# A change to a kernel

A Trainium2 kernel in Tile. Each change is traced through the code before it is run; then its result is given, and at the end why.

## The reference

~~~python
import numpy as np
import jax
import jax.numpy as jnp
def _softmax(x, axis=-1):
    return jax.nn.softmax(x, axis=axis)
def _gelu(x):
    return jax.nn.gelu(x, approximate=True)
def _silu(x):
    return jax.nn.silu(x)
def _sigmoid(x):
    return jax.nn.sigmoid(x)
def _layernorm(x, axis=-1, eps=1e-5):
    m = jnp.mean(x, axis=axis, keepdims=True)
    v = jnp.var(x, axis=axis, keepdims=True)
    return (x - m) / jnp.sqrt(v + eps)
def _scatter_add(tgt, idx, src, axis=0):
    return tgt.at[idx].add(src)
def _segment_sum(src, seg, n):
    return jax.ops.segment_sum(src, seg, n)
kernel_name = 'mk_gnn_resnorm_d1_gnn_768_125b85'
def setup_inputs(seed: int = 0):
    np.random.seed(seed)
    _w = jnp.asarray
    def _rec_inputs():
        import jax
        import jax.numpy as jnp
        _gk = jax.random.key(seed)
        x = -0.000364 + 1 * jax.random.normal(jax.random.fold_in(_gk, 1), (10000, 768), jnp.float32)
        _s = jax.random.randint(jax.random.fold_in(_gk, 2), (80000,), 0, 10000, jnp.int32)
        _d = jax.random.randint(jax.random.fold_in(_gk, 3), (80000,), 0, 10000, jnp.int32)
        _loop = jnp.arange(10000, dtype=jnp.int32)
        src = jnp.concatenate([_s, _d, _loop])
        dst = jnp.concatenate([_d, _s, _loop])
        _o = jnp.argsort(dst, stable=True)
        src = src[_o]
        dst = dst[_o]
        return x, src, dst
    x, src, dst = _rec_inputs()
    def _L0_gnn_setup():
        import jax, jax.numpy as jnp
        import numpy as np
        N_NODES = 20000
        N_EDGES = 160000
        IN_DIM = 768
        HID = 256
        HEADS = 4
        OUT_DIM = 768
        LN_EPS = 1e-05
        def _add_self_loops(edge_index, n):
            loop = jnp.arange(n, dtype=edge_index.dtype)
            return jnp.concatenate([edge_index, jnp.stack([loop, loop])], axis=1)
        def gat_conv(x, edge_index, W, a_src, a_dst, bias, heads, out_ch, concat):
            n = x.shape[0]
            ei = _add_self_loops(edge_index, n)
            src, dst = (ei[0], ei[1])
            xl = (x @ W).reshape(n, heads, out_ch)
            alpha_src = jnp.einsum('nhc,hc->nh', xl, a_src)
            alpha_dst = jnp.einsum('nhc,hc->nh', xl, a_dst)
            e = jax.nn.leaky_relu(alpha_src[src] + alpha_dst[dst], 0.2)
            m = jax.ops.segment_max(e, dst, num_segments=n)
            e = jnp.exp(e - m[dst])
            s = jax.ops.segment_sum(e, dst, num_segments=n)
            alpha = e / (s[dst] + 1e-16)
            msg = xl[src] * alpha[:, :, None]
            out = jax.ops.segment_sum(msg, dst, num_segments=n)
            out = out.reshape(n, heads * out_ch) if concat else out.mean(axis=1)
            return out + bias
        def layer_norm(x, g, b):
            mu = jnp.mean(x, axis=-1, keepdims=True)
            var = jnp.var(x, axis=-1, keepdims=True)
            return (x - mu) * jax.lax.rsqrt(var + LN_EPS) * g + b
        key = jax.random.key(seed)
        ks = jax.random.split(key, 16)
        s = 0.02
        HC = HID * HEADS
        return {'x': jax.random.normal(ks[0], (N_NODES, IN_DIM), jnp.float32), 'edge_index': jax.random.randint(ks[1], (2, N_EDGES), 0, N_NODES, jnp.int64 if jax.config.jax_enable_x64 else jnp.int32), 'W1': jax.random.normal(ks[2], (IN_DIM, HC), jnp.float32) * s, 'a_src1': jax.random.normal(ks[3], (HEADS, HID), jnp.float32) * s, 'a_dst1': jax.random.normal(ks[4], (HEADS, HID), jnp.float32) * s, 'b1': jnp.zeros((HC,), jnp.float32), 'g1': jnp.ones((HC,), jnp.float32), 'be1': jnp.zeros((HC,), jnp.float32), 'Wr1': jax.random.normal(ks[5], (IN_DIM, HC), jnp.float32) * s, 'br1': jnp.zeros((HC,), jnp.float32), 'W2': jax.random.normal(ks[6], (HC, OUT_DIM), jnp.float32) * s, 'a_src2': jax.random.normal(ks[7], (1, OUT_DIM), jnp.float32) * s, 'a_dst2': jax.random.normal(ks[8], (1, OUT_DIM), jnp.float32) * s, 'b2': jnp.zeros((OUT_DIM,), jnp.float32), 'g2': jnp.ones((OUT_DIM,), jnp.float32), 'be2': jnp.zeros((OUT_DIM,), jnp.float32), 'Wr2': jax.random.normal(ks[9], (HC, OUT_DIM), jnp.float32) * s, 'br2': jnp.zeros((OUT_DIM,), jnp.float32)}
    _L0_gnn_all = _L0_gnn_setup()
    _L0_gnn_in = {k: v for k, v in _L0_gnn_all.items() if k in ('W1', 'a_src1', 'a_dst1', 'b1', 'g1', 'be1', 'Wr1', 'br1', 'W2', 'a_src2', 'a_dst2', 'b2', 'g2', 'be2', 'Wr2', 'br2', )}
    del _L0_gnn_all
    return {
        "x": x,
        "src": src,
        "dst": dst,
        "L0_gnn_W1": _L0_gnn_in["W1"],
        "L0_gnn_a_src1": _L0_gnn_in["a_src1"],
        "L0_gnn_a_dst1": _L0_gnn_in["a_dst1"],
        "L0_gnn_b1": _L0_gnn_in["b1"],
        "L0_gnn_g1": _L0_gnn_in["g1"],
        "L0_gnn_be1": _L0_gnn_in["be1"],
        "L0_gnn_Wr1": _L0_gnn_in["Wr1"],
        "L0_gnn_br1": _L0_gnn_in["br1"],
        "L0_gnn_W2": _L0_gnn_in["W2"],
        "L0_gnn_a_src2": _L0_gnn_in["a_src2"],
        "L0_gnn_a_dst2": _L0_gnn_in["a_dst2"],
        "L0_gnn_b2": _L0_gnn_in["b2"],
        "L0_gnn_g2": _L0_gnn_in["g2"],
        "L0_gnn_be2": _L0_gnn_in["be2"],
        "L0_gnn_Wr2": _L0_gnn_in["Wr2"],
        "L0_gnn_br2": _L0_gnn_in["br2"],
    }
def reference(x, src, dst, L0_gnn_W1, L0_gnn_a_src1, L0_gnn_a_dst1, L0_gnn_b1, L0_gnn_g1, L0_gnn_be1, L0_gnn_Wr1, L0_gnn_br1, L0_gnn_W2, L0_gnn_a_src2, L0_gnn_a_dst2, L0_gnn_b2, L0_gnn_g2, L0_gnn_be2, L0_gnn_Wr2, L0_gnn_br2):
    import jax
    import jax.numpy as jnp
    def _L0_gnn_ref(x, edge_index, W1, a_src1, a_dst1, b1, g1, be1, Wr1, br1, W2, a_src2, a_dst2, b2, g2, be2, Wr2, br2):
        import jax, jax.numpy as jnp
        import numpy as np
        N_NODES = 20000
        N_EDGES = 160000
        IN_DIM = 768
        HID = 256
        HEADS = 4
        OUT_DIM = 768
        LN_EPS = 1e-05
        def _add_self_loops(edge_index, n):
            loop = jnp.arange(n, dtype=edge_index.dtype)
            return jnp.concatenate([edge_index, jnp.stack([loop, loop])], axis=1)
        def gat_conv(x, edge_index, W, a_src, a_dst, bias, heads, out_ch, concat):
            n = x.shape[0]
            ei = _add_self_loops(edge_index, n)
            src, dst = (ei[0], ei[1])
            xl = (x @ W).reshape(n, heads, out_ch)
            alpha_src = jnp.einsum('nhc,hc->nh', xl, a_src)
            alpha_dst = jnp.einsum('nhc,hc->nh', xl, a_dst)
            e = jax.nn.leaky_relu(alpha_src[src] + alpha_dst[dst], 0.2)
            m = jax.ops.segment_max(e, dst, num_segments=n)
            e = jnp.exp(e - m[dst])
            s = jax.ops.segment_sum(e, dst, num_segments=n)
            alpha = e / (s[dst] + 1e-16)
            msg = xl[src] * alpha[:, :, None]
            out = jax.ops.segment_sum(msg, dst, num_segments=n)
            out = out.reshape(n, heads * out_ch) if concat else out.mean(axis=1)
            return out + bias
        def layer_norm(x, g, b):
            mu = jnp.mean(x, axis=-1, keepdims=True)
            var = jnp.var(x, axis=-1, keepdims=True)
            return (x - mu) * jax.lax.rsqrt(var + LN_EPS) * g + b
        h0 = x
        h = gat_conv(x, edge_index, W1, a_src1, a_dst1, b1, HEADS, HID, True)
        h = layer_norm(h, g1, be1)
        h = jax.nn.relu(h)
        h = h + (h0 @ Wr1 + br1)
        h1 = h
        h = gat_conv(h, edge_index, W2, a_src2, a_dst2, b2, 1, OUT_DIM, False)
        h = layer_norm(h, g2, be2)
        h = h + (h1 @ Wr2 + br2)
        return h
    edge_index = jnp.stack([src, dst])
    x = _layernorm(x + _L0_gnn_ref(x, edge_index, L0_gnn_W1, L0_gnn_a_src1, L0_gnn_a_dst1, L0_gnn_b1, L0_gnn_g1, L0_gnn_be1, L0_gnn_Wr1, L0_gnn_br1, L0_gnn_W2, L0_gnn_a_src2, L0_gnn_a_dst2, L0_gnn_b2, L0_gnn_g2, L0_gnn_be2, L0_gnn_Wr2, L0_gnn_br2), axis=-1)
    return x
~~~

## The kernel

This version passes the check below. Parts that the changes do not touch are left out, as marked.

~~~python
import itertools
import math
from contextlib import ExitStack, contextmanager
import concourse.bass as bass
import concourse.tile as tile
from concourse import mybir
from concourse._compat import with_exitstack
from concourse.bass import ds
from concourse.masks import make_identity
F32 = mybir.dt.float32
I32 = mybir.dt.int32
BF16 = mybir.dt.bfloat16
AF = mybir.ActivationFunctionType
OP = mybir.AluOpType
AX = mybir.AxisListType
P = 128
BANK = 512
# ... lines 18 to 25 left out
G = 4
RING1 = 29
RING2 = 41
LEAD = 3
QUAD = 32
# ... lines 31 to 50 left out
def gnn_kernel(ctx, tc, x, x_cols, src, dst, src_col, dst_col, W1, a_src1, a_dst1, b1, g1, be1, Wr1, br1,
# ... lines 52 to 56 left out
    C1, C2 = H1 * DH1, H2 * DH2
    R1, R2 = C1 + 2 * H1 + 1, C2 + 2 * H2
    NT = -(-N // P)
    NP = NT * P
    NCH = src_col.shape[1]
    NA = dst.shape[0] // (P * P)
    CAPS = slot_counts(N, n_edges)
    SLOTS = CAPS
    TURNS = list(range(NT - 1, -1, -2))
    TURNS += sorted(set(range(NT)) - set(TURNS))
    FIRST, TOTAL = [0] * NT, 0
    for t in TURNS:
        FIRST[t], TOTAL = TOTAL, TOTAL + SLOTS[t]
    WAVES = [(n - 1) // G for n in SLOTS]
    SINGLE = sum(n - G * w for n, w in zip(SLOTS, WAVES))
    COLUMN, ALONE, WAVE = [0] * TOTAL, [0] * NT, [0] * NT
    a = w = 0
    for t in TURNS:
        ALONE[t], WAVE[t], u = a, w, SLOTS[t] - G * WAVES[t]
# ... lines 76 to 78 left out
    PSUM = bass.MemoryType.PSUM
    K0, K1 = D0 // P, C1 // P
# ... lines 81 to 88 left out
    consts = ctx.enter_context(tc.tile_pool(name="consts", bufs=1))
    ps_big = ps_tr = None
    @contextmanager
    def psum_for_products():
        nonlocal ps_big, ps_tr
        with tc.tile_pool(name="ps_big", bufs=2, space=PSUM) as ps_big, \
                tc.tile_pool(name="ps_tr", bufs=2, space=PSUM) as ps_tr:
            yield
    ident = consts.tile([P, P], F32, name="ident")
# ... lines 98 to 103 left out
    slots = consts.tile([P, TOTAL], I32, name="slots")
    order = consts.tile([P, NT], I32, name="order")
    loops = consts.tile([P, NT], F32, name="loops")
    fits = consts.tile([1, 1], I32, name="fits")
    lift = consts.tile([P, 1], F32, name="lift")
# ... lines 109 to 131 left out
        p = (pool or ps_big).tile([P, 2 * BANK], F32, name="big")
# ... lines 133 to 158 left out
    def prepare():
        with tc.tile_pool(name="prep", bufs=1, side="right") as pool, \
                tc.tile_pool(name="prep2", bufs=2, side="right") as pool2:
# ... lines 162 to 175 left out
            last = pool.tile([P, NA], F32, name="last")
# ... lines 177 to 183 left out
            NB = NT + 1
# ... lines 185 to 189 left out
            at = pool.tile([P, NB], I32, name="at")
# ... lines 191 to 232 left out
            before = pool.tile([P, NT + 1, D], BF16, name="before")
# ... lines 234 to 376 left out
    def divided(small, h_, acc, total, bias, heads, dh):
        inv = small.tile([P, heads], F32, name="inv")
# ... lines 379 to 387 left out
    class Ring:
        def __init__(self, pool, table, row, size, own, index, more=0):
            self.table, self.size, self.own, self.issued, self.index = table, size, own, 0, index
            self.row = row
            self.rows = pool.tile([P, size, row + more], F32, name="ring")
        def fetch(self, upto):
            for q in range(self.issued, min(upto, TOTAL)):
                if q in self.own:
                    nc.sync.dma_start(self.slot(q)[:, :self.row],
                                      self.table[self.own[q] * P:(self.own[q] + 1) * P, :])
                elif q < self.size or self.own:
                    gather(self.slot(q)[:, :self.row], self.table[:, :], self.index(q))
                else:
                    gather(self.slot(q)[:, :self.row], self.table[:, :], self.index(q), bounds_check=NP - 1,
                           oob_is_err=False)
                self.issued = q + 1
        def slot(self, q):
            return self.rows[:, q % self.size, :]
        def parts(self, lo, hi):
# ... lines 407 to 411 left out
    def logits(small, ring, lo, hi, ad, heads, c, top=None):
# ... lines 413 to 437 left out
    def doubled(e, t):
        nc.vector.tensor_scalar(e[:, 0], e[:, 0], loops[:, TURNS[t]:TURNS[t] + 1], None, op0=OP.mult)
    def multiply(row, e, dh):
        for h in range(e.shape[1]):
            s = slice(h * dh, (h + 1) * dh)
            nc.scalar.activation(row[:, s], row[:, s], AF.Copy, scale=e[:, h:h + 1])
    def weigh(acc, row, e, dh, shared=False):
        if shared:
            c = e.shape[1] * dh
            nc.vector.tensor_add(acc[:, :c], acc[:, :c], row[:, :c])
            return
        for h in range(e.shape[1]):
            s = slice(h * dh, (h + 1) * dh)
            nc.vector.scalar_tensor_tensor(acc[:, s], row[:, s], e[:, h:h + 1], acc[:, s],
                                           op0=OP.mult, op1=OP.add)
    def attend_parts(small, ring, acc, h_, ad, bias, heads, dh, t, summed):
        c = heads * dh
        groups = -(-SLOTS[t] * 2 // ring.size)
        cuts = [FIRST[t] + SLOTS[t] * g // groups for g in range(groups + 1)]
        top = total = None
        nc.vector.memset(acc[:, :c], 0.0)
        for lo, hi in zip(cuts, cuts[1:]):
            e, new = logits(small, ring, lo, hi, ad, heads, c, top)
            if lo == FIRST[t]:
                doubled(e, t)
            part = small.tile([P, heads], F32, name="part")
            nc.vector.reduce_sum(part, e.rearrange("p k h -> p h k"), axis=AX.X)
            if top is not None:
                fade = small.tile([P, heads], F32, name="fade")
                nc.vector.tensor_sub(fade, top, new)
                nc.scalar.activation(fade, fade, AF.Exp)
                for h in range(heads):
                    s = slice(h * dh, (h + 1) * dh)
                    nc.vector.tensor_scalar(acc[:, s], acc[:, s], fade[:, h:h + 1], None, op0=OP.mult)
                nc.vector.tensor_mul(fade, total, fade)
                nc.vector.tensor_add(part, part, fade)
            top, total = new, part
            sums, m = summed(lo, e)
            for q in range(lo + m, hi):
                shared = q >= lo + m + (hi - lo - m) // 3
                if shared:
                    multiply(ring.slot(q), e[:, q - lo], dh)
                weigh(acc, ring.slot(q), e[:, q - lo], dh, shared=shared)
            nc.vector.tensor_add(acc[:, :c], acc[:, :c], sums[:, :c])
            ring.fetch(hi + ring.size)
# ... lines 483 to 485 left out
    def deviation(small, parts):
        st = small.tile([P, len(parts), 6], F32, name="st")
        for j, a in enumerate(parts):
# ... lines 489 to 494 left out
    def scaled(to, parts, mean_and_deviation, g, b):
        mean, inv = mean_and_deviation
        c = 0
        for a in parts:
            d = c + a.shape[1]
            nc.vector.scalar_tensor_tensor(to[:, c:d], a, mean, g[:, c:d], op0=OP.subtract, op1=OP.mult)
            c = d
        nc.vector.reciprocal(inv, inv)
        nc.vector.scalar_tensor_tensor(to, to, inv, b, op0=OP.mult, op1=OP.add)
    def load(s, w):
        nc.sync.dma_start(s[:, :, :w.shape[1]], w.rearrange("(k p) n -> p k n", p=P))
    def spread_br1(pool, name):
        to = pool.tile([P, K1, P], F32, name=name)
        nc.vector.tensor_copy(to, br1_c[:, :, None].to_broadcast([P, K1, P]))
        return to
    wp = ctx.enter_context(tc.tile_pool(name="wp", bufs=1, side="right"))
    w2, wr1 = (wp.tile([P, k, n], F32, name=s) for s, k, n in (("w2", K1, R2), ("wr1", K0, C1)))
    with tc.tile_pool(name="w1", bufs=1) as w1p, tc.tile_pool(name="l1", bufs=2) as io, \
# ... lines 513 to 515 left out
        def load_x(t):
            if t < NT:
                xTs[t] = io.tile([P, K0, P], F32, name="xT", bufs=3)
# ... lines 519 to 528 left out
        nc.scalar.dma_start(table2[NP:NP + 1, :], none[:, C1 - C2:C1 + 2 * H2])
        b1_b = w1p.tile([P, R1], F32, name="none")[:, :C1]
        nc.scalar.dma_start(b1_b, bass.AP(tensor=b1.tensor, offset=b1.offset, ap=[[0, P], [1, C1]]))
        def weight_steps():
            with nc.allow_non_contiguous_dma(reason="1024 numbers"):
                nc.scalar.dma_start(br1_c, br1.rearrange("(k p) -> p k", p=P))
            yield
            yield
            brT = spread_br1(w1p, "brT")
            load(w2, W2)
            for i, a in enumerate((a_dst2, a_src2)):
                vec = spread(w1p, a, "a2")
                for k in range(K1):
                    yield
                    m = io.tile([P, C1], F32, name="scr")[:, :C2]
                    nc.vector.tensor_mul(m, w2[:, k, :C2], vec)
                    nc.scalar.activation(m, m, AF.Copy, accum_out=w2[:, k, C2 + i:C2 + i + 1])
            load(wr1, Wr1)
            yield
            q = product(brT, w2, R2)
            row = io.tile([P, R1], F32, name="row")
            nc.scalar.copy(row[:, :R2], q[:, :R2])
            nc.vector.tensor_add(lift, row[:, C2:C2 + 1], row[:, C2 + 1:R2])
            nc.scalar.dma_start(shift, row[0:1, :C2])
        steps = itertools.zip_longest(prepare(), weight_steps())
        for t in range(NT):
            p = product(xTs.pop(t), w1, C1)
            row = io.tile([P, R1], F32, name="row")
            nc.scalar.copy(row[:, :C1], p[:, :C1])
            for i, vec in enumerate((ad_b, as_b)):
                m = io.tile([P, C1], F32, name="scr")
                nc.vector.tensor_mul(m, p[:, :C1], vec)
                for h in range(H1):
                    s = slice(h * DH1, (h + 1) * DH1)
                    nc.scalar.activation(m[:, s], m[:, s], AF.Copy,
                                         accum_out=row[:, C1 + i * H1 + h:C1 + i * H1 + h + 1])
            nc.gpsimd.tensor_add(row[:, :C1], row[:, :C1], b1_b)
            load_x(t + 2)
            nc.sync.dma_start(table1[t * P:(t + 1) * P, :R1 - 1], row[:, :R1 - 1])
            next(steps, None)
        for _ in steps:
            pass
    SLOTS, FIRST, WAVES, ALONE, WAVE = ([v[t] for t in TURNS] for v in (SLOTS, FIRST, WAVES, ALONE, WAVE))
    def nodes(t):
        return order[:, TURNS[t]:TURNS[t] + 1]
    def ordered_layer1():
        with tc.tile_pool(name="b1", bufs=1) as pool, tc.tile_pool(name="small1", bufs=2) as small, \
                tc.tile_pool(name="ps_acc1", bufs=2, space=PSUM) as ps_acc, \
                tc.tile_pool(name="ps_h1", bufs=2, space=PSUM) as ps_half, \
                tc.tile_pool(name="ps_r1", bufs=1, space=PSUM) as ps_r, tc.manual_schedule():
            ring = Ring(pool, table1, R1, RING1, {}, lambda q: slots[:, COLUMN[q]:COLUMN[q] + 1])
            def fetch_x(t):
                xt = pool.tile([P, D0], F32, name="xt")
                gather(xt, x[:, :], nodes(t))
                return xt
            def halves(to, a):
                moves, per = [], BANK // P
                for j in range(0, to.shape[1], per):
                    m = min(per, to.shape[1] - j)
                    p = ps_half.tile([P, BANK], F32, name="half").rearrange("p (k n) -> p k n", n=P)
                    for i in range(m):
                        nc.tensor.transpose(p[:, i, :], a[:, (j + i) * P:(j + i + 1) * P], ident)
                    moves.append(lambda j=j, m=m, p=p: nc.scalar.copy(to[:, j:j + m, :], p[:, :m, :]))
                return moves
            def from_x(t):
                xT = pool.tile([P, K0, P], F32, name="xT")
                moves = halves(xT, xt)
                nc.sync.dma_start(x_d[t], xt)
                return xT, moves
            xt = fetch_x(0)
            ring.fetch(RING1)
            g1_b, be1_b = (spread(pool, v, n) for v, n in ((g1, "g1"), (be1, "be1")))
            def on_pe(t):
                return min(max(SLOTS[t] // 2 - 5, 1), ON_PE1, SLOTS[t])
            def summed(acc, diagonals, e, q, lo, hi, m):
                for k in range(lo, hi):
                    for i in range(H1):
                        nc.scalar.activation(diagonals[:, k * H1 + i, :], ident, AF.Copy,
                                             scale=e[:, k, i:i + 1])
                for k in range(lo, hi):
                    for i in range(H1):
                        c, d = i * DH1, (i + 1) * DH1
                        nc.tensor.matmul(acc[:, c:d], diagonals[:, k * H1 + i, :], ring.slot(q + k)[:, c:d],
                                         start=(k == 0 and c % BANK == 0),
                                         stop=(k == m - 1 and (d % BANK == 0 or d == C1)),
                                         skip_group_check=True)
            def weights_of(t):
                n, m = SLOTS[t], on_pe(t)
                e, _ = logits(small, ring, FIRST[t], FIRST[t] + n, ring.slot(FIRST[t])[:, C1:C1 + H1], H1, C1)
                yield e
                normalised(small, e, H1, t)
                acc = ps_acc.tile([P, 2 * BANK], F32, name="acc")
                diagonals = pool.tile([P, ON_PE1 * H1, P], F32, name="diagonals")
                for lo, hi in ((0, min(m, 2)), (min(m, 2), m)):
                    summed(acc, diagonals, e, FIRST[t], lo, hi, m)
                    yield acc
            def shared(t, k):
                return (k - on_pe(t)) % SHARE > 0
            last = None
            full = None
            ready = []
            ahead = iter(())
            def store(t):
                nonlocal full
                row = pool.tile([P, R2], F32, name="row")
                for c, q in full:
                    nc.scalar.copy(row[:, c:c + q.shape[1]], q)
                full = None
                nc.sync.dma_start(table2[TURNS[t] * P:(TURNS[t] + 1) * P, :], row)
# ... lines 638 to 641 left out
            for t in range(NT + 1):
                live, events = t < NT, []
                n = SLOTS[t] if live else 0
                first = done = on_pe(t) if live else 0
                whole = live and n <= ring.size
# ... lines 647 to 649 left out
                def multiplied(upto):
                    nonlocal done
                    while whole and done < min(upto, n):
                        if shared(t, done):
                            multiply(ring.slot(FIRST[t] + done), e[:, done], DH1)
# ... lines 655 to 657 left out
                if last:
                    r_before, means = last
                    stats = deviation(small, pieces(means[:, :C1], BANK))
                for _ in ahead:
                    pass
                if full is not None:
# ... lines 664 to 668 left out
                if last:
                    h = pool.tile([P, C1], F32, name="h")
                    scaled(h, [means[:, :C1]], stats, g1_b, be1_b)
                    nc.vector.scalar_tensor_tensor(h, h, 0.0, r_before[:, :C1], op0=OP.max, op1=OP.add)
# ... lines 673 to 675 left out
                if last:
                    hT = pool.tile([P, K1, P], F32, name="hT")
                    events = [(first + j, move) for j, move in enumerate(halves(hT, h))]
                if live and t:
                    r = product(xT, wr1, C1, ps_r)
                def to_layer2():
                    nonlocal full
                    nc.sync.dma_start(h1_d[t - 1], hT.rearrange("p k n -> p (k n)"))
                    full = []
                    for c in range(0, R2, BANK):
                        q = ps_half.tile([P, BANK], F32, name="half")[:, :min(BANK, R2 - c)]
                        for j in range(K1):
                            nc.tensor.matmul(q, hT[:, j, :], w2[:, j, c:c + q.shape[1]],
                                             start=(j == 0), stop=(j == K1 - 1))
                        full.append((c, q))
                if last:
                    events.append((first + 2, to_layer2))
                def next_x():
                    nonlocal xt
                    xt = fetch_x(t + 1)
                if t + 1 < NT:
                    events.append((first + 2, next_x))
                def due(k):
                    while events and events[0][0] <= k:
                        events.pop(0)[1]()
                if live and not whole:
                    due(n)
                    sums, acc = (ps_acc.tile([P, 2 * BANK], F32, name="acc") for _ in range(2))
                    ad = small.tile([P, H1], F32, name="ad")
                    nc.vector.tensor_copy(ad, ring.slot(FIRST[t])[:, C1:C1 + H1])
                    def some(q, e):
                        m = min(ON_PE1, e.shape[1])
                        diagonals = pool.tile([P, ON_PE1 * H1, P], F32, name="diagonals")
                        summed(sums, diagonals, e, q, 0, m, m)
                        return sums, m
                    h = pool.tile([P, C1], F32, name="h")
                    attend_parts(small, ring, h, acc, ad, None, H1, DH1, t, some)
                ready = []
                ahead = iter(())
                if whole and t + 1 < NT and SLOTS[t + 1] + LEAD <= ring.size:
                    ahead = weights_of(t + 1)
                for k in range(n if whole else 0):
                    multiplied(k + 1 + LEAD)
                    if n - LEAD <= k < n - LEAD + 2:
                        ready += itertools.islice(ahead, 1)
                    if k >= first:
                        weigh(acc, ring.slot(FIRST[t] + k), e[:, k], DH1, shared=shared(t, k))
                    ring.fetch(FIRST[t] + k + 1 + ring.size)
                    due(k)
                due(DEGREES)
                ready += itertools.islice(ahead, max(2 - len(ready), 0))
                last = None
                if live:
                    last = r, acc
            store(NT - 1)
    def ordered_layer2():
        nonlocal ps_big
        with tc.tile_pool(name="b2", bufs=1) as pool, tc.tile_pool(name="small2", bufs=2) as small, \
                tc.tile_pool(name="ps_acc2", bufs=2, space=PSUM) as ps_acc, \
                tc.tile_pool(name="ps_q2", bufs=2, space=PSUM) as ps_big, tc.manual_schedule():
            wr2 = wr1.rearrange("p k n -> p (k n)")[:, :K1 * C2].rearrange("p (k n) -> p k n", n=C2)
            load(wr2, Wr2)
            parts = pieces(w2.rearrange("p k n -> p (k n)")[:, :6 * C1], C1)
            QUADS = [slice(g * QUAD, (g + 1) * QUAD) for g in range(G)]
            wide = pool.tile([P, (TOTAL - SINGLE) // G, G], I32, name="wide")
            narrow = slots[:, SINGLE:].rearrange("p (j s) -> p j s", s=G)
            for s, to in enumerate(QUADS):
                for g, come in enumerate(QUADS):
# ... lines 744 to 754 stand in the diff
            rest, flat = full, ring.rows.rearrange("p k n -> p (k n)")
            def at_end(n):
                nonlocal rest
                rest -= n
                return flat[:, rest:rest + n]
            brT = at_end(C1).rearrange("p (k n) -> p k n", n=P)
            nc.vector.tensor_copy(brT, br1_c[:, :, None].to_broadcast([P, K1, P]))
            firsts = [(at_end(C1), at_end(D0)) for _ in range(min(2, NT))][::-1]
            whole = rest // (R2 + 1)
            assert SLOTS[0] <= whole and NT > 1
            nc.vector.memset(ring.rows[:, :whole, R2], 1.0)
            def fetch_x(t):
                hT, xt = firsts[t] if t < 2 else (parts[t % 2], parts[2 + t % 2][:, :D0])
                nc.sync.dma_start(hT, h1_d[t])
                nc.sync.dma_start(xt, x_d[t])
                return hT.rearrange("p (k n) -> p k n", n=P), xt
            ins = {0: fetch_x(0)}
            ring.fetch(whole)
            adds = [parts[4][:, :C2], parts[5][:, :C2]]
            for to, v in zip(adds, (shift, br2)):
                nc.sync.dma_start(to, bass.AP(tensor=v.tensor, offset=v.offset, ap=[[0, P], [1, C2]]))
            b2_b = spread(pool, b2, "b2", nc.sync)
            ins[1] = fetch_x(1)
            g2_b, be2_b = (spread(pool, v, n, nc.sync) for v, n in ((g2, "g2"), (be2, "be2")))
            nc.vector.tensor_add(b2_b, b2_b, adds[0])
            nc.vector.tensor_add(be2_b, be2_b, adds[1])
            number = pool.tile([P, 1], F32, name="number")
            nc.gpsimd.iota(number, pattern=[[0, 1]], base=0, channel_multiplier=1,
                           allow_small_or_imprecise_dtypes=True)
            quad = pool.tile([P, G], F32, name="quad")
            mask = pool.tile([P, QUAD], F32, name="mask")
            for g, s in enumerate(QUADS):
                nc.vector.tensor_scalar(mask[s], node[s, s], number[s], None, op0=OP.is_equal)
            nc.vector.memset(quad, 0.0)
            for g, s in enumerate(QUADS):
# ... lines 790 to 806 stand in the diff
                    z = QUADS[0]
                    nc.vector.reduce_max(top[z, 0], f[z, :, :G].rearrange("p s g -> p g s"), axis=AX.X)
                    nc.vector.tensor_max(top[z, 0], top[z, 0], f[z, :, G])
                    nc.vector.tensor_add(top[z, 0], top[z, 0], f[z, :, G + 1])
                    nc.vector.tensor_copy(top[z, 1], f[z, :, G + 1])
                    leaky(top[z, 0], top[z, 0])
                    for s in QUADS[1:]:
# ... lines 814 to 876 stand in the diff
                nc.vector.tensor_add(h, h, r[:, :C2])
                mean, inv = deviation(small, pieces(h, C2 // 2))
                yield
                nc.vector.reciprocal(inv, inv)
                less = small.tile([P, 1], F32, name="less")
                nc.vector.scalar_tensor_tensor(less, mean, -1.0, inv, op0=OP.mult, op1=OP.mult)
                nc.scalar.activation(h, h, AF.Identity, bias=less, scale=inv)
                nc.gpsimd.indirect_dma_start(
# ... lines 885 to 910 stand in the diff
        def scaled_norm(small, a, n, g, b):
            mean, inv = inverse_deviation(small, a, n)
            nc.vector.scalar_tensor_tensor(a, a, mean, g, op0=OP.subtract, op1=OP.mult)
            nc.vector.scalar_tensor_tensor(a, a, inv, b, op0=OP.mult, op1=OP.add)
        def plain_norm(small, a, n):
            mean, inv = inverse_deviation(small, a, n)
            nc.vector.tensor_scalar(a, a, mean, inv, op0=OP.subtract, op1=OP.mult)
        def after_layer1(work, small, acc, total, xt, wr1, w2, wr2, vec):
            b1_b, g1_b, be1_b, br1_b = vec
            h = work.tile([P, C1], F32, name="h")
            r = product(transposed(work, xt, D0, "xT"), wr1, C1)
            rb = work.tile([P, C1], F32, name="rb")
            nc.vector.tensor_add(rb, r[:, :C1], br1_b)
            divided(small, h, acc, total, b1_b, H1, DH1)
            scaled_norm(small, h, C1, g1_b, be1_b)
            nc.vector.scalar_tensor_tensor(h, h, 0.0, rb, op0=OP.max, op1=OP.add)
            hT = transposed(work, h, C1, "hT")
            q = product(hT, w2, R2)
            row = work.tile([P, R2], F32, name="row")
            nc.scalar.copy(row, q[:, :R2])
            q = product(hT, wr2, C2)
            nc.vector.tensor_add(xt, q[:, :C2], xt)
            return row, xt
        def after_layer2(keep, small, acc, total, r2, vec):
            b2_b, g2_b, be2_b = vec
            h = keep.tile([P, C2], F32, name="h")
            divided(small, h, acc, total, b2_b, H2, DH2)
            scaled_norm(small, h, C2, g2_b, be2_b)
            nc.vector.tensor_add(h, h, r2)
            plain_norm(small, h, C2)
            return h
        def layer2_vectors(pool):
            b2_b, g2_b, be2_b, br2_b = (spread(pool, v, n) for v, n in
                                        ((b2, "b2"), (g2, "g2"), (be2, "be2"), (br2, "br2")))
            nc.vector.tensor_add(be2_b, be2_b, br2_b)
            return b2_b, g2_b, be2_b
        def rows_of(t):
            return min(P, N - t * P)
        def find_bounds(bounds):
            with tc.tile_pool(name="find", bufs=1) as pool:
                rows = pool.tile([P, NA, P], I32, name="rows")
                nc.sync.dma_start(rows, bass.AP(tensor=dst.tensor, offset=0,
                                                ap=[[P, P], [P * P, NA], [1, P]]))
                ends = pool.tile([P, 2, NA], F32, name="ends")
                nc.vector.tensor_reduce(ends[:, 0], rows, axis=AX.X, op=OP.min)
                nc.vector.tensor_reduce(ends[:, 1], rows, axis=AX.X, op=OP.max)
                least, most = (pool.tile([P, NA, P], F32, name=n) for n in ("least", "most"))
                for i, to in enumerate((least, most)):
                    for a in range(NA):
                        p = ps_tr.tile([P, BANK // P, P], F32, name="tr")
                        nc.tensor.transpose(p[:, 0, :], ends[:, i, a:a + 1].to_broadcast([P, P]), ident)
                        nc.vector.tensor_copy(to[:, a, :], p[:, 0, :])
                span = pool.tile([P, 2], F32, name="span")
                for i in range(2):
                    nc.gpsimd.iota(span[:, i:i + 1], pattern=[[0, 1]], base=i * (P - 1),
# ... lines 966 to 969 left out
                nc.vector.scalar_tensor_tensor(hit, least.rearrange("p a e -> p (a e)"), span[:, 1:2], hit,
                                               op0=OP.is_le, op1=OP.mult)
                at = pool.tile([P, NA * P], F32, name="at")
                got = pool.tile([P, 2], F32, name="got")
                for i, (step, base) in enumerate(((-1, NA * P), (1, 1))):
                    nc.gpsimd.iota(at, pattern=[[step, NA * P]], base=base, channel_multiplier=0,
                                   allow_small_or_imprecise_dtypes=True)
                    nc.vector.tensor_mul(at, at, hit)
                    nc.vector.reduce_max(got[:, i:i + 1], at, axis=AX.X)
                nc.vector.tensor_scalar(got[:, 0:1], got[:, 0:1], -1.0, float(NA * P), op0=OP.mult, op1=OP.add)
                nc.vector.tensor_tensor(got[:, 0:1], got[:, 0:1], got[:, 1:2], op=OP.min)
                nc.vector.tensor_copy(bounds, got)
        def attend_chunks(keep, work, small, lists, table, row, heads, dh, t):
            srcs, dsts, bounds = lists
            c = heads * dh
            zg = BANK // P // heads
            acc = keep.tile([P, row], F32, name="gacc")
            nc.sync.dma_start(acc, table[t * P:(t + 1) * P, :])
            top = keep.tile([P, heads], F32, name="top")
            nc.vector.tensor_copy(top, acc[:, c + heads:c + 2 * heads])
# ... lines 990 to 994 left out
            nc.vector.tensor_add(tmp, top, adm[:, :heads])
# ... lines 996 to 1000 left out
            with tc.For_i(lo, hi, G) as i:
                idx = small.tile([P, G], I32, name="idx")
                nc.vector.tensor_copy(idx, srcs[:, ds(i, G)])
                own = small.tile([P, G], F32, name="own")
                nc.vector.tensor_scalar(own, dsts[:, ds(i, G)], float(-t * P), None, op0=OP.add)
                xg = work.tile([P, G, row], F32, name="gx")
# ... lines 1007 to 1009 left out
                nc.vector.tensor_tensor(hot, node[:, None, :].to_broadcast([P, G, P]),
                                        own[:, :, None].to_broadcast([P, G, P]), op=OP.is_equal)
                off = work.tile([P, G, P], F32, name="off")
                nc.gpsimd.tensor_scalar(off, hot, BIG, -BIG, op0=OP.mult, op1=OP.add)
                hotT = work.tile([P, G, P], F32, name="hotT")
                ph = ps_tr.tile([P, BANK // P, P], F32, name="tr")
                for g in range(G):
                    nc.tensor.transpose(ph[:, g, :], hot[:, g, :], ident)
                nc.scalar.copy(hotT, ph)
                tops = small.tile([P, G, heads], F32, name="tops")
                for g in range(0, G, zg):
                    z = work.tile([P, zg, heads, P], F32, name="z")
                    nc.vector.tensor_tensor(
                        z, off[:, g:g + zg, None, :].to_broadcast([P, zg, heads, P]),
                        xg[:, g:g + zg, c + heads:c + 2 * heads, None].to_broadcast([P, zg, heads, P]), op=OP.add)
                    pz = ps_tr.tile([P, BANK // P, P], F32, name="tr")
                    for j in range(zg):
                        for h in range(heads):
                            nc.tensor.transpose(pz[:, j * heads + h, :], z[:, j, h, :], ident)
                    nc.vector.reduce_max(tops[:, g:g + zg, :].rearrange("p g h -> p (g h)"), pz, axis=AX.X)
                best = small.tile([P, heads], F32, name="best")
                nc.vector.reduce_max(best, tops.rearrange("p g h -> p h g"), axis=AX.X)
                nc.vector.tensor_max(top, top, best)
                tmp = small.tile([P, heads], F32, name="tmp")
                nc.vector.tensor_add(tmp, top, adm[:, :heads])
# ... lines 1035 to 1040 left out
                sel = ps_tr.tile([P, BANK // P, P], F32, name="tr").rearrange("p a b -> p (a b)")
# ... lines 1042 to 1050 left out
                tot = ps_tr.tile([P, BANK // P, P], F32, name="tr")[:, 0, :heads]
                agg = ps_big.tile([P, 2 * BANK], F32, name="big")
                for g in range(G):
                    nc.tensor.matmul(tot, hot[:, g, :], e[:, g, :], start=(g == 0), stop=(g == G - 1))
                for g in range(G):
# ... lines 1056 to 1058 left out
                    for h in range(heads):
                        for k in range(h * dh, (h + 1) * dh, BANK):
                            ke = min((h + 1) * dh, k + BANK)
                            nc.tensor.matmul(agg[:, k:ke], wt[:, h, :], xg[:, g, k:ke],
                                             start=(g == 0 and k % BANK == 0),
                                             stop=(g == G - 1 and (ke % BANK == 0 or ke == c)),
                                             skip_group_check=True)
                for h in range(heads):
                    s = slice(h * dh, (h + 1) * dh)
                    nc.vector.scalar_tensor_tensor(acc[:, s], acc[:, s], fade[:, h:h + 1], agg[:, s],
                                                   op0=OP.mult, op1=OP.add)
# ... lines 1070 to 1072 left out
        with ExitStack() as s:
            s.enter_context(psum_for_products())
            lp = s.enter_context(tc.tile_pool(name="lists", bufs=1))
# ... lines 1076 to 1080 left out
            wr2 = weights(lp, Wr2, "wr2")
# ... lines 1082 to 1084 left out
            with tc.tile_pool(name="gkeep", bufs=1) as keep, tc.tile_pool(name="gwork", bufs=1) as work, \
                    tc.tile_pool(name="gsmall", bufs=1) as small:
                for t in range(NT):
                    xt = keep.tile([P, D0], F32, name="xt")
                    r = rows_of(t)
                    if r < P:
                        nc.vector.memset(xt, 0.0)
                    nc.sync.dma_start(xt[:r], x[t * P:t * P + r, :])
                    acc, total = attend_chunks(keep, work, small, lists, table1, R1, H1, DH1, t)
                    row, r2 = after_layer1(work, small, acc, total, xt, wr1, w2, wr2, vec1)
                    nc.sync.dma_start(table2[t * P:(t + 1) * P, :], row)
                    nc.sync.dma_start(res2[t * P:(t + 1) * P, :], r2)
            with tc.tile_pool(name="gv2", bufs=1) as vp, tc.tile_pool(name="gkeep2", bufs=1) as keep, \
                    tc.tile_pool(name="gwork2", bufs=1) as work, tc.tile_pool(name="gsmall2", bufs=1) as small:
                vec2 = layer2_vectors(vp)
                for t in range(NT):
                    r2 = keep.tile([P, C2], F32, name="r2")
                    nc.sync.dma_start(r2, res2[t * P:(t + 1) * P, :])
                    acc, total = attend_chunks(keep, work, small, lists, table2, R2, H2, DH2, t)
# ... lines 1104 to 1151 left out
~~~

## The check

Each version is built for the chip and then run in the instruction-level simulator with its race detector on. The run must end, and the outputs must be finite and agree with the reference within bounds. A version can fail by a data race, a semaphore race, a deadlock, NaN or inf, wrong values, a read of memory that it has not written, or a refusal by the build. The simulator fills memory that was never written with NaN and refuses most reads of bytes that still belong to an earlier tile. Tile gives a tile its slot at its first write; tiles of one tag take their slots in the order in which the code first writes them, while other ready work may be reordered; a deadlock over slots is found when the kernel is built.

## Change 1, to the kernel above

~~~diff
--- before.py
+++ after.py
@@ -744,11 +744,12 @@
                     nc.vector.tensor_copy(wide[to, :, g], narrow[come, :, s])
             own, at = {}, {}
             for t in range(NT):
-                own[FIRST[t] + G * WAVES[t]] = TURNS[t]
+                own[FIRST[t]] = TURNS[t]
+                u = SLOTS[t] - G * WAVES[t]
                 for k in range(SLOTS[t]):
-                    j, g = WAVE[t] + k // G, k % G
-                    c = ALONE[t] + k - G * WAVES[t]
-                    at[FIRST[t] + k] = (wide[:, j, g:g + 1] if k < G * WAVES[t] else slots[:, c:c + 1])
+                    j, g = WAVE[t] + (k - u) // G, (k - u) % G
+                    c = ALONE[t] + k
+                    at[FIRST[t] + k] = slots[:, c:c + 1] if k < u else wide[:, j, g:g + 1]
             ring = Ring(pool, table2, R2, RING2, own, at.get, more=1)
             assert max(SLOTS) <= RING2 and G * QUAD == P
             full = RING2 * (R2 + 1)
@@ -790,17 +791,19 @@
                 nc.vector.memset(quad[s, g:g + 1], 1.0)
             def exponents(t):
                 n, w = SLOTS[t], WAVES[t]
-                m = G * w
+                u = n - G * w
                 e = small.tile([P, RING2], F32, name="e")[:, :n]
                 for a, b, rows in ring.parts(FIRST[t], FIRST[t] + n):
                     nc.vector.tensor_copy(e[:, a - FIRST[t]:b - FIRST[t]], rows[:, :, C2 + 1])
                 F = G + 2
                 f = small.tile([P, G, F], F32, name="f")
-                nc.vector.tensor_add(f[:, 0, G + 1:], ring.slot(FIRST[t] + m)[:, C2:C2 + 1], lift)
-                nc.vector.reduce_max(f[:, 0, G:G + 1], e[:, m:], axis=AX.X)
-                top = small.tile([P, 2, G], F32, name="top")
+                ad = f[:, 0, G + 1:]
+                nc.vector.tensor_add(ad, ring.slot(FIRST[t])[:, C2:C2 + 1], lift)
+                nc.vector.reduce_max(f[:, 0, G:G + 1], e[:, :u], axis=AX.X)
+                peak = small.tile([P, 1], F32, name="peak")
                 if w:
-                    waves = e[:, :m].rearrange("p (j g) -> p j g", g=G)
+                    top = small.tile([P, 2, G], F32, name="top")
+                    waves = e[:, u:].rearrange("p (j g) -> p j g", g=G)
                     nc.vector.reduce_max(f[:, 0, :G], waves.rearrange("p j g -> p g j"), axis=AX.X)
                     for g in range(1, G):
                         nc.vector.tensor_copy(f[QUADS[0], g, :], f[QUADS[g], 0, :])
@@ -814,63 +817,65 @@
                         nc.vector.tensor_copy(top[s], top[z])
                     mine = small.tile([P, G], F32, name="mine")
                     nc.vector.tensor_mul(mine, top[:, 0], quad)
-                    peak = small.tile([P, 1], F32, name="peak")
                     nc.vector.reduce_sum(peak, mine, axis=AX.X)
                     nc.vector.tensor_tensor(waves, waves, top[:, None, 1, :].to_broadcast([P, w, G]), op=OP.add)
                 else:
-                    peak = small.tile([P, 1], F32, name="peak")
-                    nc.vector.tensor_add(peak, f[:, 0, G:G + 1], f[:, 0, G + 1:])
+                    nc.vector.tensor_add(peak, f[:, 0, G:G + 1], ad)
                     leaky(peak, peak)
-                nc.vector.tensor_scalar(e[:, m:], e[:, m:], f[:, 0, G + 1:], None, op0=OP.add)
+                nc.vector.tensor_scalar(e[:, :u], e[:, :u], ad, None, op0=OP.add)
                 leaky(e, e)
                 if w:
                     nc.vector.tensor_tensor(waves, waves, top[:, None, 0, :].to_broadcast([P, w, G]),
                                             op=OP.subtract)
-                nc.vector.tensor_scalar(e[:, m:], e[:, m:], peak, None, op0=OP.subtract)
+                nc.vector.tensor_scalar(e[:, :u], e[:, :u], peak, None, op0=OP.subtract)
                 nc.scalar.activation(e, e, AF.Exp)
                 return e
-            def summed(t, e):
-                m = G * WAVES[t]
-                nc.vector.tensor_scalar(e[:, m:m + 1], e[:, m:m + 1], loops[:, TURNS[t]:TURNS[t] + 1], None,
-                                        op0=OP.mult)
-                acc = ps_acc.tile([P, 2 * BANK], F32, name="acc")
-                if not m:
-                    return acc
-                spots = pool.tile([P, G * (RING2 // G), QUAD], F32, name="spots", bufs=2)[:, :m]
-                nc.vector.tensor_tensor(spots, mask[:, None, :].to_broadcast([P, m, QUAD]),
-                                        e[:, :m, None].to_broadcast([P, m, QUAD]), op=OP.mult)
-                for k in range(0, m, G):
+            def weighed(t, e):
+                n, w = SLOTS[t], WAVES[t]
+                u = n - G * w
+                spots = None
+                if w:
+                    spots = pool.tile([P, G * (RING2 // G), QUAD], F32, name="spots", bufs=2)[:, :n - u]
+                    nc.vector.tensor_tensor(spots, mask[:, None, :].to_broadcast([P, n - u, QUAD]),
+                                            e[:, u:, None].to_broadcast([P, n - u, QUAD]), op=OP.mult)
+                nc.vector.tensor_scalar(e[:, :1], e[:, :1], loops[:, TURNS[t]:TURNS[t] + 1], None, op0=OP.mult)
+                h = parts[4 + t % 2][:, :R2 + 1]
+                for k in range(u):
+                    row = ring.slot(FIRST[t] + k)
+                    if k:
+                        nc.vector.scalar_tensor_tensor(h, row, e[:, k:k + 1], h, op0=OP.mult, op1=OP.add)
+                    else:
+                        nc.vector.tensor_scalar(h, row, e[:, :1], None, op0=OP.mult)
+                return spots
+            def summed(t, spots, acc):
+                w = WAVES[t]
+                q = FIRST[t] + SLOTS[t] - G * w
+                for j in range(w):
                     for c in range(0, R2 + 1, BANK):
                         d = min(R2 + 1, c + BANK)
                         for g, s in enumerate(QUADS):
-                            nc.tensor.matmul(acc[s, c:d], spots[:, k + g, :],
-                                             ring.slot(FIRST[t] + k + g)[:, c:d],
-                                             start=(k == 0), stop=(k == m - G), skip_group_check=True)
-                return acc
-            def singles(t, e, acc):
-                c, m = R2 + 1, G * WAVES[t]
-                for k in range(m, SLOTS[t]):
-                    row = ring.slot(FIRST[t] + k)[:, :c]
-                    if k:
-                        nc.vector.scalar_tensor_tensor(acc[:, :c], row, e[:, k:k + 1], acc[:, :c],
-                                                       op0=OP.mult, op1=OP.add)
-                    else:
-                        nc.vector.tensor_scalar(acc[:, :c], row, e[:, :1], None, op0=OP.mult)
-            def residual(t):
+                            nc.tensor.matmul(acc[s, c:d], spots[:, G * j + g, :], ring.slot(q + G * j + g)[:, c:d],
+                                             start=(j == 0), stop=(j == w - 1), skip_group_check=True)
+                    yield
+            def residual(t, r):
                 hT, xt = ins.pop(t)
-                r = ps_big.tile([P, 2 * BANK], F32, name="big")
                 for c in range(0, C2, BANK):
                     d = min(C2, c + BANK)
-                    nc.tensor.matmul(r[:, c:d], ident, xt[:, c:d], start=True, stop=False)
+                    nc.tensor.matmul(r[:, c:d], ident, xt[:, c:d], start=True, stop=False, skip_group_check=True)
                     for j in range(K1):
-                        nc.tensor.matmul(r[:, c:d], hT[:, j, :], wr2[:, j, c:d], start=False, stop=(j == K1 - 1))
-                return r
+                        nc.tensor.matmul(r[:, c:d], hT[:, j, :], wr2[:, j, c:d], start=False, stop=(j == K1 - 1),
+                                         skip_group_check=True)
+                        if j % 2:
+                            yield
             def norms(t, acc, r):
-                h = parts[4 + t % 2][:, :C2]
+                whole_h = parts[4 + t % 2]
+                h = whole_h[:, :C2]
+                if acc is not None:
+                    nc.vector.tensor_add(whole_h[:, :R2 + 1], whole_h[:, :R2 + 1], acc[:, :R2 + 1])
                 inv = small.tile([P, 1], F32, name="inv")
-                nc.vector.tensor_scalar(inv, acc[:, R2:R2 + 1], 1e-16, None, op0=OP.add)
+                nc.vector.tensor_scalar(inv, whole_h[:, R2:R2 + 1], 1e-16, None, op0=OP.add)
                 nc.vector.reciprocal(inv, inv)
-                nc.vector.scalar_tensor_tensor(h, acc[:, :C2], inv, b2_b, op0=OP.mult, op1=OP.add)
+                nc.vector.scalar_tensor_tensor(h, h, inv, b2_b, op0=OP.mult, op1=OP.add)
                 stats = deviation(small, pieces(h, C2 // 2))
                 yield
                 scaled(h, [h], stats, g2_b, be2_b)
@@ -885,26 +890,42 @@
                     out=out, out_offset=bass.IndirectOffsetOnAxis(ap=nodes(t), axis=0),
                     in_=h, in_offset=None, bounds_check=N - 1, oob_is_err=False)
                 yield
+            def residual_of(t):
+                r = ps_big.tile([P, 2 * BANK], F32, name="big")
+                return r, residual(t, r)
             q = product(brT, wr2, C2)
-            rs = {0: residual(0)}
+            r, steps = residual_of(0)
+            for _ in steps:
+                pass
             last = iter(())
             for t in range(NT):
                 e = exponents(t)
                 next(last, None)
-                acc = summed(t, e)
+                spots = weighed(t, e)
+                if t:
+                    ring.fetch(FIRST[t] + SLOTS[t] - G * WAVES[t] + RING2)
                 next(last, None)
                 if not t:
                     nc.vector.tensor_add(be2_b, be2_b, q[:, :C2])
+                acc = ps_acc.tile([P, 2 * BANK], F32, name="acc") if WAVES[t] else None
+                sums = summed(t, spots, acc) if WAVES[t] else iter(())
+                steps = iter(())
                 if t + 1 < NT:
-                    rs[t + 1] = residual(t + 1)
+                    r_next, steps = residual_of(t + 1)
+                next(sums, None)
+                for _ in sums:
+                    next(steps, None)
+                    next(steps, None)
+                for _ in steps:
+                    pass
                 if not t:
                     nc.vector.memset(ring.rows[:, whole:, R2], 1.0)
-                singles(t, e, acc)
                 next(last, None)
                 ring.fetch(FIRST[t] + SLOTS[t] + RING2)
                 if t + 2 < NT:
                     ins[t + 2] = fetch_x(t + 2)
-                last = norms(t, acc, rs.pop(t))
+                last = norms(t, acc, r)
+                r = r_next
             for _ in last:
                 pass
     def general_path():
~~~

### Trace

1. The hunks, in order.
- Index hunk: the own row moves from `FIRST[t] + G * WAVES[t]` to `FIRST[t]`. The `u` single slots come first and the waves follow. It touches `own`, `at`, `slots` and `wide`.
- `exponents`: `e[:, :u]` holds singles and `e[:, u:]` holds waves. `ad` names `f[:, 0, G + 1:]`. `peak` is always allocated, `top` only under `if w`.
- `weighed` (new): builds `spots`, scales `e[:, :1]` by `loops`, and sums singles into SBUF `parts[4 + t % 2][:, :R2 + 1]`. The old `singles` into PSUM is gone.
- `summed` and `residual` become generators, and the residual matmuls get `skip_group_check=True`.
- `norms`: adds `acc` into `whole_h`, then reads the total and the sums from SBUF.
- Main loop: an early `ring.fetch` for t ≥ 1, `acc` only if `WAVES[t]`, matmuls of tags `acc` and `big` interleaved, `r`/`r_next` in place of `rs`.

2. Constants. C1 = 1024, C2 = 768, R2 = 770, ring row = 771, K1 = 8, NT = 79. `full` = 41·771 = 31611. `rest` = 31611 − 1024 − 2·(1024 + 768) = 27003, so `whole` = 27003 // 771 = 35. `w2` holds 8·770 = 6160 columns, enough for six `parts` of 1024. The body of `pieces` is left out; its call passes width C1.

3. Do the slots still name the same index columns? Take n = 19: w = 18 // 4 = 4, u = 3.
- Before: k = 16..18 read `slots` column ALONE + 0..2, and k = 0..15 read `wide[WAVE + k // 4, k % 4]`.
- After: k = 0..2 read ALONE + 0..2, and k = 3..18 give (k − 3) // 4 = 0..3 with g = 0..3.

The columns are the same set, and the own row still stands at single 0. Since w = (n − 1) // 4, u lies in 1..4, so `e[:, :u]` is never empty and `e[:, :1]` is always the own row.

4. `exponents`. `ad` is written by `tensor_add(ad, ring.slot(FIRST[t])[:, C2:C2 + 1], lift)`, which reads the own row at its new place, before any read of `ad`. `e[:, u:]` has 4w columns and splits by `g=G`. Every use of `top` lies inside `if w`, after its allocation. `peak` is written in both branches before the subtract. For n = 3: w = 0, u = 3, and all of `e` goes through the singles lines.

5. `weighed`, shapes and first write. `h` is [128, 771] and `ring.slot(...)` is the whole 771-wide row, so they match. At k = 0 `tensor_scalar(h, row, e[:, :1], ...)` overwrites all 771 columns, so no old `w2` bytes are read. All operands are SBUF on VectorE and start at partition 0. `spots` reads `e[:, u:]`, disjoint from the column that `loops` scales.

6. Does the earlier write of `parts[4 + t % 2]` destroy live data?
- t = 0 and 1: `parts[4]` and `parts[5]` hold `shift` and `br2`. They are read by `tensor_add(b2_b, b2_b, adds[0])` and `tensor_add(be2_b, be2_b, adds[1])`, both traced before the loop.
- Middle t: the previous user is `norms(t − 2)`, which has three `yield`s. The three `next(last, None)` calls of trip t − 1 run it through `indirect_dma_start`. That store is traced before `weighed(t)` on a view of the tile `w2`, so Tile makes the write wait for it.
- `norms(t − 1)` runs during trip t on the other parity.
- `fetch_x` uses only `parts[0..3]`.

Nothing live is overwritten.

7. Column 770 of ones. Trip 0 reads slots below `SLOTS[0]` ≤ 35, which `memset(ring.rows[:, :whole, R2], 1.0)` covers. Slots 35..40 hold `brT` and `firsts` from element 27003 on. Their memset is traced after `for _ in steps: pass` has drained `residual(1)`, and after `product(brT, ...)`. The early fetch is guarded by `if t`, so at t = 0 no gather lands on `firsts` before the late `ring.fetch(SLOTS[0] + 41)`. Fetches write `[:, :self.row]`, 770 columns, so the ones survive.

8. Does the early fetch overwrite an unread row? With FIRST = 60, n = 19, u = 3, the previous late fetch issued up to q = 100. The early fetch goes up to 60 + 3 + 41 = 104 and issues q = 101..103, ring slots 19..21. Those slots held q = 60..62, the singles, already read by `exponents` and `weighed`. The waves q = 63..78 sit in slots 22..37 and are overwritten only by the late fetch up to 120, traced after `sums` is drained. `min(upto, TOTAL)` bounds the last trips. For t ≥ 1, `assert max(SLOTS) <= RING2` keeps each tile's rows fetched by the time its trip starts.

9. PSUM accumulation with interleaving. `acc` takes two banks, columns 0..512 and 512..771, and `r` takes two banks in pool `ps_q2`. The Trainium skill, "PSUM — Partial Sum Buffer", states that a first matmul clears the written-bits only in its own bank and written quadrants. Each `acc[s, c:d]` has `start=(j == 0)` once per bank and quadrant, and each `r[:, c:d]` starts with the `ident` matmul. An interleaved start in `r` cannot touch the bits of `acc`, nor the reverse. All four quadrants and all 771 columns of `acc` are written before `norms` reads `acc[:, :R2 + 1]`. That add has one PSUM input, which VectorE allows. The total stays 2·2 + 2·2 = 8 banks.

10. Generators. For w = 4, `next(sums)` emits wave 0. The loop emits waves 1..3 with two residual steps after each, 6 of the 8 yields, and the drain emits the rest. For w = 0, `acc` is None, `sums` is empty and `norms` skips the add. `ins.pop(t + 1)` finds the entry stored at the end of trip t − 1, or before the loop for tile 1. `norms(t, acc, r)` binds `r` before `r = r_next`. At t = 78 `r_next` still names the tile of residual 78, and the reassignment is harmless.

11. Slots and deadlock. Tag `big` has two slots: `q`, then r0, then r1. r1 needs the slot of `q`, whose last read `tensor_add(be2_b, be2_b, q[:, :C2])` is traced before `residual_of(1)`. In trip t, r(t + 1) needs r(t − 1). That tile is last read by `tensor_add(h, h, r[:, :C2])` in the second `next(last)`, ahead of the residual matmuls. `acc(t)` needs a slot freed by stage one of `norms(t − 2)`. `spots(t)` needs `summed(t − 2)`. Every release is traced before the write that needs it, so no cycle forms.

12. Values. Singles plus waves, total column included, give the same sums in fp32, added in another order. Columns 768 and 769 carry products that nothing reads after the add.

13. Weighing. No fault follows from the printed lines. The riskiest new access is the early `ring.fetch`. Its bound `FIRST[t] + SLOTS[t] - G * WAVES[t] + RING2` frees only the singles, and `if t` protects `firsts`. Next is the earlier write of `parts[4 + t % 2]`, closed by the third `next(last, None)` of the trip before. The version is expected to pass.

Verdict before the run: it passes the check (chance of passing: 88 in 100).

### Result

The version passed the check. It also gave the right result on a Trainium2 chip.

## Why change 1 passed

A near version produced NaN or inf:

~~~text
NonfiniteError: st_24121 has 68 nonfinite elements, 4.427083333333334%
~~~

From that version to this one:

~~~diff
--- before.py
+++ after.py
@@ -903,5 +903,6 @@
                 next(last, None)
                 spots = weighed(t, e)
-                ring.fetch(FIRST[t] + SLOTS[t] - G * WAVES[t] + RING2)
+                if t:
+                    ring.fetch(FIRST[t] + SLOTS[t] - G * WAVES[t] + RING2)
                 next(last, None)
                 if not t:
~~~

The riskiest line is the new early `ring.fetch(FIRST[t] + SLOTS[t] - G * WAVES[t] + RING2)`. The rule comes from the code: a fetch may refill only slots whose readers are already traced, since Tile orders accesses as traced.

For t ≥ 1 it refills only the `u` single slots, which `exponents` and `weighed` have read.

At t = 0 only `ring.fetch(whole)` has run, 35 rows. `at_end` has lent ring elements 27003 to 31610 (slots 35 to 40) to `brT` and `firsts`; `firsts[1]` holds `hT` at 29563 to 30586 and `xt` at 28795 to 29562 (slots 37 to 39). `if t:` holds the refill back until `residual(1)` is drained.

Without it, the fetch up to u + 41 writes table rows into slots 35 to 40 before `residual_of(t + 1)` reads them, so r for tile 1 is built from foreign rows, already wrong values. The message names `st_24121`, tag `st` of `deviation`: 68 of 1536 = 128·2·6 elements, the shape for `pieces(h, C2 // 2)`, and also for `pieces(means[:, :C1], BANK)` in layer 1, which this line does not touch. The tile is likely the `deviation` after `tensor_add(h, h, r[:, :C2])`; the source of the NaN is not printed. The near version on the chip: not run.

The trace in hindsight. The forecast was right. Steps 7 and 8 decided it: step 7 saw that `if t` keeps gathers off `firsts` until `residual(1)` is drained, which is the line the near version lacked. 

Step 2 took C1 = 1024, C2 = 768 and the slicing of `pieces` from the reference and left-out lines. Step 3 assumed that `COLUMN`, `ALONE` and `WAVE`, set or advanced in left-out lines, keep their layout. Step 8 rested on the left-out `ring.parts`. The pass with right values settles these for the test's inputs.

To carry over. When a prefetch into a ring is added or moved earlier, check the first trip separately: list the ring slots lent to other buffers and confirm that their last reader is traced before the first fetch that reaches them.
